# A change to a kernel

A Trainium2 kernel in raw Bass. Each change is traced through the code before it is run; then its result is given, and at the end why.

## The inputs

From the reference program:

~~~python
kernel_name = 'mk_xattn_seq_d1_seqx_r4_edb9d5'
~~~

The reference program's inputs, by name, type and shape:

~~~text
x: float32 [8, 256, 256]
ctx_1024: float32 [8, 256, 256]
mask_BxSxS2_fk0: float32 [8, 256, 256]
L0_xattn_Wq: float32 [256, 256]
L0_xattn_bq: float32 [256]
L0_xattn_Wk: float32 [256, 256]
L0_xattn_bk: float32 [256]
L0_xattn_Wv: float32 [256, 256]
L0_xattn_bv: float32 [256]
L0_xattn_Wo: float32 [256, 256]
L0_xattn_bo: float32 [256]
L0_xattn_Wg: float32 [256, 256]
L0_xattn_bg: float32 [256]
L0_xattn_W1: float32 [1024, 256]
L0_xattn_b1: float32 [1024]
L0_xattn_W2: float32 [256, 1024]
L0_xattn_b2: float32 [256]
L0_xattn_g1: float32 [256]
L0_xattn_be1: float32 [256]
L0_xattn_g2: float32 [256]
L0_xattn_be2: float32 [256]
~~~

## The kernel

This version passes the check below. Parts that the changes do not touch are left out, as marked.

~~~python
from contextlib import ExitStack
import concourse.bass as bass
from concourse import mybir
F32 = mybir.dt.float32
F16 = mybir.dt.float16
BF16 = mybir.dt.bfloat16
ALU = mybir.AluOpType
ACT = mybir.ActivationFunctionType
P = 128
BATCHES, S, D = 8, 256, 256
HEADS = 16
HD = D // HEADS
FF = 1024
NT = S // P
NK = D // P
NF = FF // P
UNITS = NF // 2
# ... lines 18 to 20 left out
SCALE = HD ** -0.5
GROUP = 4
GROUPS = HEADS // GROUP
COLS = P // GROUP
T_LAG = 2
SM_RING = 4
PT_RING = 8
PARTS = 2
STACK = 80
# ... lines 30 to 37 stand in the diff
SLOT_LN1, SLOT_XT = 1, 3
SLOT_Q, SLOT_K = 5, 8
SLOT_X_BIAS = 4
SLOT_ON, SLOT_PROJ_O = 4, 6
SLOT_MASK = 11
SLOT_L2T = 9
# ... lines 44 to 49 stand in the diff
    scratch = nc.dram_tensor("qk_scratch", [2, 2, PARTS, D, S], F16, kind="Internal").ap()
    with ExitStack() as stack:
        def sb(name, shape, dt=F32):
            return stack.enter_context(nc.sbuf_tensor(name, shape, dt))
        def bank(name):
            return stack.enter_context(nc.psum_tensor(name, [P, 512], F32))
        def sem(name):
            return stack.enter_context(nc.semaphore(name))
# ... lines 58 to 65 stand in the diff
        w1_lo = sb("w1_lo", [P, NK, FF], BF16)
        w2_hi = sb("w2_hi", [P, NF, D], F16)
        w2_lo = sb("w2_lo", [P, NF, D], BF16)
# ... lines 69 to 74 stand in the diff
        bv_wide = sb("bv_wide", [P, NK, P])
        minus_half = sb("minus_half", [P, NT])
        bog = sb("bog", [P, D])
        bias_t2 = sb("bias_t2", [P, D])
        x_in = [sb(f"x_in{p}", [P, NT, D]) for p in range(2)]
# ... lines 80 to 82 left out
        xn = sb("xn", [P, NT, D])
        xT = [sb(f"xT{q}", [P, NK, S], F16) for q in range(PARTS)]
        qk_parts = sb("qk_parts", [P, 2, PARTS, NK, S], F16)
        q_stack = [sb(f"q_stack{p}", [STACK, HEADS, S], F16) for p in range(2)]
        k_stack = [sb(f"k_stack{p}", [STACK, HEADS, S], F16) for p in range(2)]
        v_cols = [sb(f"v_cols{p}", [P, NT, HEADS, COLS]) for p in range(2)]
# ... lines 89 to 95 left out
        o_norm = sb("o_norm", [P, NT, HEADS, HD])
# ... lines 97 to 99 left out
        x_res = [sb(f"x_res{p}", [P, NT, D]) for p in range(2)]
        x_bias = sb("x_bias", [P, NT, D])
        t2 = sb("t2", [P, NT, D])
        t2_b2 = sb("t2_b2", [P, NT, D])
# ... lines 104 to 106 left out
        tn = sb("tn", [P, NT, D])
        tT = [sb(f"tT{q}", [P, NK, S], F16) for q in range(PARTS)]
        relu32 = sb("relu32", [P, 2, 2, S])
        hid = [sb(f"hid{q}", [P, NF, S], F16) for q in range(PARTS)]
        y = sb("y", [P, NT, D])
        score_bank = [bank(f"score_bank{n}") for n in range(2)]
        turn_bank = [bank(f"turn_bank{n}") for n in range(2)]
        av_bank = bank("av_bank")
        lin = [bank(f"lin{n}") for n in range(3)]
        def halves(t):
            return t[:, :].rearrange("p (h c) -> p h c", h=2)
# ... lines 118 to 125 stand in the diff
        res_loaded = [sem(f"res_loaded{p}") for p in range(2)]
        scratch_written = sem("scratch_written")
# ... lines 128 to 137 stand in the diff
        q_ready, q_hi, q_split = sem("q_ready"), sem("q_hi"), sem("q_split")
        k_ready, k_hi, k_split = sem("k_ready"), sem("k_hi"), sem("k_split")
        v_ready, v_copied = sem("v_ready"), sem("v_copied")
        mask_ready = sem("mask_ready")
        scores_ready, max_done, sub_done = sem("scores_ready"), sem("max_done"), sem("sub_done")
        turned, exp_done, av_ready, av_copied = sem("turned"), sem("exp_done"), sem("av_ready"), sem("av_copied")
        ot_ready, recip_done, o_done = sem("ot_ready"), sem("recip_done"), sem("o_done")
        on_ready, on_hi, on_split = sem("on_ready"), sem("on_hi"), sem("on_split")
        ctx_hi, ctx_split, x_bias_done = sem("ctx_hi"), sem("ctx_split"), sem("x_bias_done")
        proj_ready, t2_done, t2_b2_done = sem("proj_ready"), sem("t2_done"), sem("t2_b2_done")
        st2_done, mv2_done, var2_done = sem("st2_done"), sem("mv2_done"), sem("var2_done")
        rstd2_done, tn_done = sem("rstd2_done"), sem("tn_done")
        l2t_ready, l2t_hi, l2t_split = sem("l2t_ready"), sem("l2t_hi"), sem("l2t_split")
        f1_ready, f1_hi, f1_relu, f1_split = sem("f1_ready"), sem("f1_hi"), sem("f1_relu"), sem("f1_split")
        f2_ready, y_done = sem("f2_ready"), sem("y_done")
# ... lines 153 to 161 left out
            step(BATCHES // 2, 1, False, False, True)
        def batch(tensor, j, p, back):
            return tensor[j + (p - back) // 2, (p - back) % 2]
        def behind(i, h, lag, has_b, has_c):
            return (i - 1, h - lag, has_b) if h >= lag else (i - 2, HEADS + h - lag, has_c)
# ... lines 167 to 180 stand in the diff
                if has_a:
# ... lines 182 to 188 stand in the diff
                        sp.sem_inc(sp_passed, 1)
                    sp.dma_start(mask_in[p][:, :, :], batch(mask_t, j, p, 0)).then_inc(mask_loaded[p], 16)
# ... lines 191 to 213 stand in the diff
                                         ).then_inc(stacked[p], 16)
            run_steps(sp, step)
        @block.tensor
        def _(pe):
            def turn(dst, src):
                for k in range(2):
                    for t in range(2):
                        last = pe.transpose(dst[:, k, t * P:(t + 1) * P], src[:, t, k * P:(k + 1) * P],
                                            ident[:, :])
                return last
            def product(dst, left, right, start, stop, open_group=False):
                pairs = ((0, 0), (1, 0), (0, 1))
                for n, (a, b) in enumerate(pairs):
# ... lines 227 to 252 stand in the diff
                last.then_inc(late_mm, 1)
            def scores(b, h, p):
                if h == 0:
                    pe.wait_ge(stacked[p], nth_of_parity(b, p, 16 * 8))
                if not isinstance(b, int) or b * HEADS + h >= 2:
                    pe.wait_ge(max_done, b * HEADS * NT + (h - 1) * NT)
                for t in range(NT):
                    last = pe.matmul(halves(score_bank[h % 2])[:, t, :], q_stack[p][:, h, t * P:(t + 1) * P],
                                     k_stack[p][:, h, :], start=True, stop=True)
                last.then_inc(scores_ready, 1)
            def turn_scores(b, h):
                pe.wait_ge(sub_done, b * HEADS + h + 1)
                if not isinstance(b, int) or b * HEADS + h >= 2:
                    pe.wait_ge(exp_done, b * HEADS + h - 1)
                turn(halves(turn_bank[h % 2]), masked[:, h % SM_RING, :, :]).then_inc(turned, 1)
            def apply_v(b, g, p):
# ... lines 269 to 271 left out
                if not isinstance(b, int) or b * GROUPS + g >= 1:
                    pe.wait_ge(av_copied, b * GROUPS + g)
                for t in range(NT):
                    for j in range(GROUP):
                        h = g * GROUP + j
                        last = pe.matmul(av_bank[j * COLS:(j + 1) * COLS, 0:S], v_cols[p][:, t, h, :],
                                         probsT[:, h % PT_RING, t, :], start=t == 0, stop=t == NT - 1,
                                         skip_group_check=True)
                last.then_inc(av_ready, 1)
            def project(bank_, w):
                for m in range(NK):
                    for k in range(NK):
                        last = product(halves(bank_)[:, m, :],
                                       [t[:, w, k, m * P:(m + 1) * P] for t in (w_hi, w_lo)],
                                       [xT[0][:, k, :], xT[1][:, k, :]], k == 0, k == NK - 1)
                return last
            def step(j, p, has_a, has_b, has_c):
                i = 2 * j + p
# ... lines 290 to 297 stand in the diff
                    tb, th, present = behind(i, h, T_LAG, has_b, has_c)
                    if present:
                        turn_scores(tb, th)
                    if h % GROUP == T_LAG % GROUP:
                        tb, th, present = behind(i, h, T_LAG + GROUP, has_b, has_c)
# ... lines 303 to 309 stand in the diff
                                last = product(halves(v_bank)[:, t, :],
                                               [z[:, k, t * P:(t + 1) * P] for z in xT],
                                               [w_hi[:, WV, k, :], w_lo[:, WV, k, :]], k == 0, k == NK - 1)
                        last.then_inc(v_ready, 1)
                    if has_c and h in SLOT_OT:
                        u = SLOT_OT.index(h)
# ... lines 316 to 322 left out
                        dst = ot_bank[u][:, :].rearrange("p (t g c) -> p t g c", t=NT, g=2)
                        for g in range(2):
                            for t in range(NT):
                                last = pe.transpose(dst[:, t, g, :],
                                                    oT_wide[:, 2 * u + g, t * P:(t + 1) * P], ident[:, :])
                        last.then_inc(ot_ready, 1)
# ... lines 329 to 335 stand in the diff
                                    [w_hi[:, WG, k, :], w_lo[:, WG, k, :]], t == 0 and k == 0, False,
                                    open_group=True)
                    if has_a and h == SLOT_XT:
                        if isinstance(i, int) and i == 0:
                            pe.wait_ge(eye_in, 16)
                        pe.wait_ge(xn_done, (i + 1) * NT)
# ... lines 342 to 348 stand in the diff
                        turn(halves(on_bank), o_norm[:, :, :, :].rearrange("p t h d -> p t (h d)")
# ... lines 350 to 356 stand in the diff
                        pe.wait_ge(on_split, c + 1)
                        for t in range(NT):
                            for k in range(NK):
                                last = product(halves(proj_bank)[:, t, :], [z[:, k, t * P:(t + 1) * P] for z in oT],
                                               [w_hi[:, WO, k, :], w_lo[:, WO, k, :]], False, k == NK - 1,
# ... lines 362 to 376 stand in the diff
                        if u == 3:
                            pe.wait_ge(f1_relu, c * NF + 2)
                        for half in range(2):
                            m = 2 * u + half
                            for k in range(NK):
                                last = product(halves(f1_bank[u])[:, half, :],
                                               [w[:, k, m * P:(m + 1) * P] for w in (w1_hi, w1_lo)],
                                               [tT[0][:, k, :], tT[1][:, k, :]], k == 0, k == NK - 1)
                        last.then_inc(f1_ready, 1)
                    if has_c and h in SLOT_F2:
# ... lines 387 to 392 stand in the diff
                                    last = product(halves(f2_bank)[:, t, :], [z[:, k, t * P:(t + 1) * P] for z in hid],
                                                   [w2_hi[:, k, :], w2_lo[:, k, :]],
                                                   k == 0 and t == 0, k == NF - 1, open_group=True)
# ... lines 396 to 420 stand in the diff
                c = i - 2
                for h in range(HEADS):
                    tb, th, present = behind(i, h, T_LAG, has_b, has_c)
                    if present:
                        act.wait_ge(turned, tb * HEADS + th + 1)
                        if not isinstance(tb, int) or tb * HEADS + th >= PT_RING:
# ... lines 427 to 429 left out
                    if h % GROUP == T_LAG % GROUP:
                        tb, th, present = behind(i, h, T_LAG + GROUP, has_b, has_c)
                        if present:
                            g = th // GROUP
                            act.wait_ge(av_ready, tb * GROUPS + g + 1)
                            act.copy(oT_wide[:, g, :], av_bank[:, 0:S]).then_inc(av_copied, 1)
                    if has_c and h == SLOT_ON:
                        act.wait_ge(on_ready, c + 1)
                        act.copy(oT[0][:, :, :], halves(on_bank)).then_inc(on_hi, 1)
                    if has_a and h == SLOT_XT:
                        act.wait_ge(xt_ready, i + 1)
                        act.copy(xT[0][:, :, :], halves(xt_bank)).then_inc(xt_hi, 1)
                    for slot, kind, ready, bank_, hi in ((SLOT_Q, 0, q_ready, q_bank, q_hi),
                                                         (SLOT_K, 1, k_ready, k_bank, k_hi)):
# ... lines 444 to 452 stand in the diff
                                               ACT.Identity, bias=bias).then_inc(hi, 1)
                    if has_c and h == SLOT_L2T:
                        act.wait_ge(l2t_ready, c + 1)
                        act.copy(tT[0][:, :, :], halves(l2t_bank)).then_inc(l2t_hi, 1)
                    if has_c and h in SLOT_F1:
                        u = SLOT_F1.index(h)
# ... lines 459 to 461 left out
                        for half in range(2):
                            m = 2 * u + half
                            act.activation(relu32[:, u % 2, half, :], halves(f1_bank[u])[:, half, :], ACT.Relu,
                                           bias=bias_h[:, m:m + 1]).then_inc(f1_relu, 1)
                        act.wait_ge(f1_relu, c * NF + 2 * u + 2)
                        act.copy(hid[0][:, 2 * u:2 * u + 2, :], relu32[:, u % 2, :, :]).then_inc(f1_hi, 1)
                    if has_b and h == SLOT_CTX:
                        act.wait_ge(ctx_loaded[q], nth_of_parity(i - 1, q, 16))
                        act.copy(cT[0][:, :, :], ctx_in[q][:, :, :]).then_inc(ctx_hi, 1)
# ... lines 471 to 479 stand in the diff
                    act.wait_ge(late_done, 1)
                if has_c:
                    act.wait_ge(y_done, c + 1)
                    act.dma_start(batch(out_t, j, p, 2), y[:, :, :]).then_inc(y_free, 16)
            run_steps(act, step)
            act.wait_ge(y_free, (BATCHES + 1) * 16)
        @block.vector
        def _(dve):
            def moments(src, stats, mv, var, sems, b):
# ... lines 489 to 491 left out
                for t in range(NT):
                    dve.wait_ge(st_done, b * NT + t + 1)
                    dve.sem_inc(dve_passed, 1)
                    dve.bn_aggr(mv[:, t, :], stats[:, t, :]).then_inc(mv_done, 1)
                dve.wait_ge(mv_done, (b + 1) * NT)
                dve.tensor_scalar(var[:, :], mv[:, :, 1], EPS, None, ALU.add).then_inc(var_done, 1)
            def normalize(src, mv, rstd, dst, rstd_done, done, b):
                dve.wait_ge(rstd_done, b + 1)
# ... lines 500 to 536 stand in the diff
                dve.wait_ge(hi_sem, count)
                dve.tensor_tensor(dst, halves(bank_), hi, ALU.subtract).then_inc(split, 1)
            def step(j, p, has_a, has_b, has_c):
                i = 2 * j + p
                q = 1 - p
                c = i - 2
                for h in range(HEADS + 1):
                    s = h - 1
                    if has_c and s in SLOT_OT:
                        u = SLOT_OT.index(s)
                        wide = ot_bank[u][:, :].rearrange("p (t h c) -> p t h c", t=NT, c=COLS)
                        heads = slice(u * HEADS // 2, (u + 1) * HEADS // 2)
                        dve.wait_ge(ot_ready, c * 2 + u + 1)
                        dve.reciprocal(recip[:, :, heads], wide[:, :, :, HD]).then_inc(recip_done, 1)
                        dve.wait_ge(recip_done, c * 2 + u + 1)
                        dve.tensor_tensor(o_norm[:, :, heads, :], wide[:, :, :, 0:HD],
                                          recip[:, :, heads].unsqueeze(3).to_broadcast([P, NT, HEADS // 2, HD]),
                                          ALU.mult).then_inc(o_done, 1)
                    if has_c and s == SLOT_ON:
# ... lines 556 to 561 stand in the diff
                        dve.tensor_tensor(t2[:, :, :], halves(proj_bank), x_bias[:, :, :],
                                          ALU.add).then_inc(t2_done, 1)
                        dve.wait_ge(t2_done, c + 1)
                        moments(t2, stats2, mv2, var2, (st2_done, mv2_done, var2_done), c)
                    if has_c and s == SLOT_PROJ_O + 1:
                        normalize(t2, mv2, rstd2, tn, rstd2_done, tn_done, c)
# ... lines 568 to 573 stand in the diff
                                dve.scalar_tensor_tensor(qk_parts[:, kind, 1, m, :], halves(bank_)[:, m, :],
                                                         bias, qk_parts[:, kind, 0, m, :],
                                                         ALU.add, ALU.subtract).then_inc(split, 1)
                    if has_c and s == SLOT_L2T:
                        low_part(tT[1][:, :, :], l2t_bank, tT[0][:, :, :], l2t_hi, c + 1, l2t_split)
                    if has_c and s in SLOT_F1:
                        u = SLOT_F1.index(s)
                        dve.wait_ge(f1_hi, c * UNITS + u + 1)
                        dve.tensor_tensor(hid[1][:, 2 * u:2 * u + 2, :], relu32[:, u % 2, :, :],
                                          hid[0][:, 2 * u:2 * u + 2, :], ALU.subtract).then_inc(f1_split, 1)
                    if has_b and s == SLOT_CTX:
                        dve.wait_ge(ctx_hi, i)
                        dve.tensor_tensor(cT[1][:, :, :], ctx_in[q][:, :, :], cT[0][:, :, :],
                                          ALU.subtract).then_inc(ctx_split, 1)
                    if h < HEADS and has_b:
# ... lines 589 to 593 left out
                        if not isinstance(b, int) or b * HEADS + h >= SM_RING:
                            dve.wait_ge(turned, b * HEADS + h + 1 - SM_RING)
                        dve.sem_inc(dve_passed, 1)
                        for t in range(NT):
                            dve.tensor_tensor_reduce(masked[:, ring, t, :], halves(score_bank[h % 2])[:, t, :],
                                                     mask_bias[q][:, t, :], 1.0, LOWEST, ALU.add, ALU.max,
                                                     top[:, ring, t:t + 1]).then_inc(max_done, 1)
                    if has_a and h == SLOT_LN1 and not (isinstance(i, int) and i == 0):
                        dve.wait_ge(x_loaded[p], nth_of_parity(i, p, 16))
                        moments(x_in[p], stats1, mv1, var1, (st1_done, mv1_done, var1_done), i)
                    if has_a and h == SLOT_LN1 + 1 and not (isinstance(i, int) and i == 0):
                        dve.wait_ge(xt_ready, i)
                        normalize(x_in[p], mv1, rstd1, xn, rstd1_done, xn_done, i)
                    if has_a and h == SLOT_MASK:
# ... lines 608 to 613 stand in the diff
                    dve.wait_ge(y_free, (c + 1) * 16)
# ... lines 615 to 620 stand in the diff
            pool.memset(minus_half[:, :], -0.5).then_inc(half_set, 1)
            def inverse_root(rstd, var, var_done, rstd_done, b):
# ... lines 623 to 644 stand in the diff
                i = 2 * j + p
                c = i - 2
                for h in range(HEADS):
                    sb_, sh, present = behind(i, h, 1, has_b, has_c)
                    if present:
                        ring = sh % SM_RING
                        pool.wait_ge(max_done, (sb_ * HEADS + sh + 1) * NT)
                        pool.tensor_tensor(masked[:, ring, :, :], masked[:, ring, :, :],
                                           top[:, ring, :].unsqueeze(2).to_broadcast([P, NT, S]),
# ... lines 654 to 660 stand in the diff
                        inverse_root(rstd1, var1, var1_done, rstd1_done, i)
                    if has_c and h == SLOT_PROJ_O + 1:
                        inverse_root(rstd2, var2, var2_done, rstd2_done, c)
                    if has_c and h == SLOT_T2_B2:
# ... lines 665 to 672 stand in the diff
    import concourse.bacc as bacc
    from concourse.bass_utils import run_bass_kernel_spmd
    a = {k.replace("L0_xattn_", ""): np.asarray(v) for k, v in inputs.items()}
    def columns(v):
        return v.reshape(-1, P).T
    arrays = {
# ... lines 679 to 682 left out
        "W1T": a["W1"].T, "W2T": a["W2"].T,
        "cols": np.concatenate([columns(a[n]) for n in ("g1", "be1", "bq", "bk", "bv", "g2", "be2", "b1")], axis=1),
        "rows": np.stack([a["bo"], a["bg"], a["b2"]]),
# ... lines 686 to 689 left out
    args = [nc.dram_tensor(k, v.shape, mybir.dt.from_np(v.dtype), kind="ExternalInput").ap()
            for k, v in arrays.items()]
    args.append(nc.dram_tensor("out", (BATCHES, S, D), F32, kind="ExternalOutput").ap())
# ... lines 693 to 695 left out
~~~

## The check

Each version is built for the chip and then run in the instruction-level simulator with its race detector on. The run must end, and the outputs must be finite and agree with the reference within bounds. A version can fail by a data race, a semaphore race, a deadlock, NaN or inf, wrong values, a read of memory that it has not written, or a refusal by the build. The simulator fills memory that was never written with NaN and refuses most reads of bytes that still belong to an earlier tile.

## Change 1, to the kernel above

~~~diff
--- before.py
+++ after.py
@@ -30,8 +30,11 @@
 Q_PARTS = (0, 0, 1, 1)
 K_PARTS = (0, 1, 0, 1)
 C_G1, C_BE1, C_B, C_G2, C_BE2, C_B1 = 0, 2, 4, 10, 12, 14
+H_COL = 8
 N_COLS = 22
-WQ, WK, WV, WO, WG = range(5)
+WQ, WK, WV, WO, WG, W1, W2 = range(7)
+PARTS_DONE = {WQ: NK, WK: 2 * NK, WV: 3 * NK, W1: 4 * NK, WO: 4 * NK + 1, WG: 4 * NK + 2, W2: 4 * NK + 4}
+W2_HALVES = [slice(n * NF // 2, (n + 1) * NF // 2) for n in range(2)]
 SLOT_V = 0
 SLOT_OT = (1, 3)
 SLOT_PROJ_CTX = (1, 2)
@@ -44,6 +47,7 @@
 SLOT_F1 = (10, 11, 12, 13)
 SLOT_F2 = {13: (0,), 14: (1,), 15: (2, 3)}
 SLOT_T2_B2 = 12
+SLOT_OG_PARTS, SLOT_W2_PARTS = 9, (11, 13)
 SLOT_CTX = 13
 def build(nc, x, ctxT, mask, wqT, wkT, wvT, woT, wgT, w1T, w2T, cols, rows, eye, out):
     x_t, mask_t, ctx_t, out_t = (v.rearrange("(j e) (t p) d -> j e p t d", e=2, p=P) for v in (x, mask, ctxT, out))
@@ -58,8 +62,6 @@
         w_raw = sb("w_raw", [P, 5, NK, D])
         w1_raw = sb("w1_raw", [P, NK, FF])
         w2_raw = sb("w2_raw", [P, NF, D])
-        w_scaled = sb("w_scaled", [P, 3, NK, D])
-        w1_scaled = sb("w1_scaled", [P, NK, FF])
         w_hi = sb("w_hi", [P, 5, NK, D], F16)
         w_lo = sb("w_lo", [P, 5, NK, D], BF16)
         w1_hi = sb("w1_hi", [P, NK, FF], F16)
@@ -69,6 +71,7 @@
         col = sb("col", [P, N_COLS])
         row = sb("row", [P, 3, D])
         ident = sb("ident", [P, P])
+        gain_q = sb("gain_q", [P, NK])
         bias_qkv = sb("bias_qkv", [P, 6])
         bias_q = sb("bias_q", [P, 2])
         bias_h = sb("bias_h", [P, NF])
@@ -118,8 +121,10 @@
         v_bank, ot_bank, proj_bank, xt_bank = lin[2], [lin[0], lin[2]], lin[1], lin[0]
         q_bank, on_bank, k_bank, l2t_bank = lin[0], lin[2], lin[0], lin[2]
         f1_bank, f2_bank = [lin[1], lin[0], lin[2], lin[1]], lin[0]
+        first_k_bank = lin[1]
         cols_in, eye_in, rows_in = sem("cols_in"), sem("eye_in"), sem("rows_in")
-        qkv_in, og_in, w1_in, w2_in = sem("qkv_in"), sem("og_in"), sem("w1_in"), sem("w2_in")
+        qkv_in = [sem(f"{n}_in") for n in ("wq", "wk", "wv")]
+        og_in, w1_in, w2_in = sem("og_in"), sem("w1_in"), sem("w2_in")
         x_loaded = [sem(f"x_loaded{p}") for p in range(2)]
         mask_loaded = [sem(f"mask_loaded{p}") for p in range(2)]
         ctx_loaded = [sem(f"ctx_loaded{p}") for p in range(2)]
@@ -128,10 +133,9 @@
         stacked = [sem(f"stacked{p}") for p in range(2)]
         y_free = sem("y_free")
         dve_passed, sp_passed = sem("dve_passed"), sem("sp_passed")
-        w_scaled_done, w_hi_done, w_lo_done = sem("w_scaled_done"), sem("w_hi_done"), sem("w_lo_done")
-        wx_hi_done, wx_lo_done, w1_scaled_done = sem("wx_hi_done"), sem("wx_lo_done"), sem("w1_scaled_done")
+        gain_done, w_hi_done, w_lo_done = sem("gain_done"), sem("w_hi_done"), sem("w_lo_done")
         bias_mm, bias_done, late_mm, late_done = sem("bias_mm"), sem("bias_done"), sem("late_mm"), sem("late_done")
-        zeroed, half_set = sem("zeroed"), sem("half_set")
+        v_zeroed, q_zeroed, k_zeroed, half_set = sem("v_zeroed"), sem("q_zeroed"), sem("k_zeroed"), sem("half_set")
         st1_done, mv1_done, var1_done = sem("st1_done"), sem("mv1_done"), sem("var1_done")
         rstd1_done, xn_done = sem("rstd1_done"), sem("xn_done")
         xt_ready, xt_hi, xt_split = sem("xt_ready"), sem("xt_hi"), sem("xt_split")
@@ -167,14 +171,21 @@
         block = stack.enter_context(nc.Block())
         @block.sync
         def _(sp):
+            def load_weight(n, w, loaded):
+                sp.dma_start(w_raw[:, n, :, :], w.rearrange("(k p) n -> p k n", p=P)).then_inc(loaded, 16)
+            sp.dma_start(x_in[0][:, :, :], x_t[0, 0]).then_inc(x_loaded[0], 16)
             sp.dma_start(col[:, :], cols).then_inc(cols_in, 16)
-            sp.dma_start(x_in[0][:, :, :], x_t[0, 0]).then_inc(x_loaded[0], 16)
-            for n, w in ((WQ, wqT), (WK, wkT), (WV, wvT)):
-                sp.dma_start(w_raw[:, n, :, :], w.rearrange("(k p) n -> p k n", p=P)).then_inc(qkv_in, 16)
+            load_weight(WQ, wqT, qkv_in[WQ])
             sp.dma_start(ident[:, :], eye).then_inc(eye_in, 16)
-            for n, w in ((WO, woT), (WG, wgT)):
-                sp.dma_start(w_raw[:, n, :, :], w.rearrange("(k p) n -> p k n", p=P)).then_inc(og_in, 16)
-            sp.dma_start(row[:, :, :], rows.partition_broadcast(P)).then_inc(rows_in, 16)
+            load_weight(WK, wkT, qkv_in[WK])
+            load_weight(WV, wvT, qkv_in[WV])
+            sp.dma_start(w1_raw[:, :, :], w1T.rearrange("(k p) n -> p k n", p=P)).then_inc(w1_in, 16)
+            sp.dma_start(x_in[1][:, :, :], x_t[0, 1]).then_inc(x_loaded[1], 16)
+            def late_loads():
+                load_weight(WO, woT, og_in)
+                load_weight(WG, wgT, og_in)
+                sp.dma_start(row[:, :, :], rows.partition_broadcast(P)).then_inc(rows_in, 16)
+                sp.dma_start(w2_raw[:, :, :], w2T.rearrange("(k p) n -> p k n", p=P)).then_inc(w2_in, 16)
             def step(j, p, has_a, has_b, has_c):
                 i = 2 * j + p
                 q = 1 - p
@@ -182,7 +193,6 @@
                     if not isinstance(i, int) or i >= 2:
                         sp.wait_ge(xn_done, (i - 1) * NT)
                         sp.sem_inc(sp_passed, 1)
-                    if not isinstance(i, int) or i >= 1:
                         sp.dma_start(x_in[p][:, :, :], batch(x_t, j, p, 0)).then_inc(x_loaded[p], 16)
                     if not isinstance(i, int) or i >= 2:
                         sp.wait_ge(mask_ready, i - 1)
@@ -191,23 +201,21 @@
                 if has_b:
                     sp.dma_start(ctx_in[q][:, :, :], batch(ctx_t, j, p, 1)).then_inc(ctx_loaded[q], 16)
                     sp.dma_start(x_res[q][:, :, :], batch(x_t, j, p, 1)).then_inc(res_loaded[q], 16)
+                if isinstance(i, int) and i == 1:
+                    late_loads()
                 if has_a:
                     if not isinstance(i, int) or i >= 2:
                         sp.wait_ge(stacked[p], nth_of_parity(i - 2, p, 16 * 8))
                         sp.sem_inc(sp_passed, 1)
                         sp.wait_ge(scores_ready, (i - 1) * HEADS)
                         sp.sem_inc(sp_passed, 1)
-                    sp.wait_ge(q_split, (i + 1) * NK)
-                    sp.sem_inc(sp_passed, 1)
-                    sp.dma_start(scratch[p, 0].rearrange("t (k p) s -> p t k s", p=P),
-                                 qk_parts[:, 0, :, :, :]).then_inc(scratch_written, 16)
-                    sp.wait_ge(k_split, (i + 1) * NK)
-                    sp.sem_inc(sp_passed, 1)
-                    sp.dma_start(scratch[p, 1].rearrange("t (k p) s -> p t k s", p=P),
-                                 qk_parts[:, 1, :, :, :]).then_inc(scratch_written, 16)
-                    sp.wait_ge(scratch_written, (i + 1) * 32)
-                    sp.sem_inc(sp_passed, 1)
-                    for kind, dst, parts in ((0, q_stack[p], Q_PARTS), (1, k_stack[p], K_PARTS)):
+                    for kind, split, dst, parts in ((0, q_split, q_stack[p], Q_PARTS), (1, k_split, k_stack[p], K_PARTS)):
+                        sp.wait_ge(split, (i + 1) * NK)
+                        sp.sem_inc(sp_passed, 1)
+                        sp.dma_start(scratch[p, kind].rearrange("t (k p) s -> p t k s", p=P),
+                                     qk_parts[:, kind, :, :, :]).then_inc(scratch_written, 16)
+                        sp.wait_ge(scratch_written, i * 32 + (kind + 1) * 16)
+                        sp.sem_inc(sp_passed, 1)
                         for n, part in enumerate(parts):
                             sp.dma_start(dst[n * HD:(n + 1) * HD, :, :],
                                          scratch[p, kind, part].rearrange("(h r) s -> r h s", r=HD)
@@ -227,26 +235,23 @@
                     last = pe.matmul(dst, left[a], right[b], start=start and n == 0,
                                      stop=stop and n == len(pairs) - 1, skip_group_check=open_group)
                 return last
-            def bias_qkv_products():
-                pe.wait_ge(cols_in, 16)
-                pe.wait_ge(qkv_in, 48)
-                for w in range(3):
-                    for m in range(NK):
-                        for k in range(NK):
-                            last = pe.matmul(lin[1][:, 2 * w + m:2 * w + m + 1],
-                                             w_raw[:, w, k, m * P:(m + 1) * P],
-                                             col[:, C_BE1 + k:C_BE1 + k + 1], start=k == 0, stop=k == NK - 1)
-                last.then_inc(bias_mm, 1)
-            def late_bias_products():
+            def shift_products(w, column, features, shift):
+                for m in range(features // P):
+                    for k in range(NK):
+                        last = pe.matmul(lin[2][:, column + m:column + m + 1], w[:, k, m * P:(m + 1) * P],
+                                         col[:, shift + k:shift + k + 1], start=k == 0, stop=k == NK - 1)
+                return last
+            def project_shift(w):
+                pe.wait_ge(qkv_in[w], 16)
+                return shift_products(w_raw[:, w, :, :], w * NK, D, C_BE1)
+            def late_shifts():
+                pe.wait_ge(bias_done, 3)
+                project_shift(WV)
                 pe.wait_ge(w1_in, 16)
-                pe.wait_ge(k_split, NK)
-                for m in range(NF):
-                    for k in range(NK):
-                        last = pe.matmul(lin[0][:, m:m + 1], w1_raw[:, k, m * P:(m + 1) * P],
-                                         col[:, C_BE2 + k:C_BE2 + k + 1], start=k == 0, stop=k == NK - 1)
-                last.then_inc(late_mm, 1)
+                shift_products(w1_raw, H_COL, FF, C_BE2).then_inc(late_mm, 1)
+            def output_of_v_bias():
                 pe.wait_ge(og_in, 32)
-                pe.wait_ge(bias_done, 3)
+                pe.wait_ge(late_done, 3)
                 for k in range(NK):
                     last = pe.matmul(lin[1][:, 0:D], bv_wide[:, k, :], w_raw[:, WO, k, :],
                                      start=k == 0, stop=k == NK - 1)
@@ -290,8 +295,8 @@
                 q = 1 - p
                 c = i - 2
                 if isinstance(i, int) and i == 1:
-                    pe.wait_ge(late_done, 3)
-                    pe.wait_ge(zeroed, 8)
+                    pe.wait_ge(q_zeroed, 1)
+                    pe.wait_ge(k_zeroed, 3)
                 for h in range(HEADS):
                     if has_b:
                         scores(i - 1, h, q)
@@ -303,7 +308,10 @@
                         if present:
                             apply_v(tb, th // GROUP, q if h >= T_LAG + GROUP else p)
                     if has_b and h == SLOT_V:
-                        if not isinstance(i, int) or i >= 2:
+                        if isinstance(i, int) and i == 1:
+                            pe.wait_ge(w_lo_done, PARTS_DONE[WV])
+                            pe.wait_ge(late_done, 2)
+                        else:
                             pe.wait_ge(v_copied, i - 1)
                         for t in range(NT):
                             for k in range(NK):
@@ -329,7 +337,8 @@
                     if has_c and h in SLOT_PROJ_CTX:
                         t = SLOT_PROJ_CTX.index(h)
                         if t == 0:
-                            pe.wait_ge(wx_lo_done, 2)
+                            pe.wait_ge(w_lo_done, PARTS_DONE[WG])
+                            pe.wait_ge(late_done, 5)
                             pe.wait_ge(ctx_split, c + 1)
                         for k in range(NK):
                             product(halves(proj_bank)[:, t, :], [z[:, k, t * P:(t + 1) * P] for z in cT],
@@ -342,7 +351,7 @@
                         if has_c:
                             pe.wait_ge(o_done, c * 2 + 1)
                         elif i >= 1:
-                            pe.wait_ge(k_split, i * NK)
+                            pe.wait_ge(q_split, i * NK)
                         turn(halves(xt_bank), xn[:, :, :]).then_inc(xt_ready, 1)
                     if has_c and h == SLOT_ON:
                         pe.wait_ge(o_done, (c + 1) * 2)
@@ -350,7 +359,9 @@
                              ).then_inc(on_ready, 1)
                     if has_a and h == SLOT_Q:
                         if isinstance(i, int) and i == 0:
-                            pe.wait_ge(w_lo_done, 3)
+                            pe.wait_ge(cols_in, 16)
+                            project_shift(WQ).then_inc(bias_mm, 1)
+                            pe.wait_ge(w_lo_done, PARTS_DONE[WQ])
                         pe.wait_ge(xt_split, i + 1)
                         project(q_bank, WQ).then_inc(q_ready, 1)
                     if has_c and h == SLOT_PROJ_O:
@@ -362,15 +373,19 @@
                                                open_group=True)
                         last.then_inc(proj_ready, 1)
                     if has_a and h == SLOT_K:
-                        pe.wait_ge(q_split, (i + 1) * NK)
-                        project(k_bank, WK).then_inc(k_ready, 1)
+                        if isinstance(i, int) and i == 0:
+                            pe.wait_ge(bias_done, 1)
+                            project_shift(WK).then_inc(bias_mm, 1)
+                            pe.wait_ge(w_lo_done, PARTS_DONE[WK])
+                        else:
+                            pe.wait_ge(q_split, (i + 1) * NK)
+                        project(first_k_bank if isinstance(i, int) and i == 0 else k_bank, WK).then_inc(k_ready, 1)
                     if has_c and h == SLOT_L2T:
                         pe.wait_ge(tn_done, (c + 1) * NT)
                         turn(halves(l2t_bank), tn[:, :, :]).then_inc(l2t_ready, 1)
                     if has_c and h in SLOT_F1:
                         u = SLOT_F1.index(h)
                         if u == 0:
-                            pe.wait_ge(wx_lo_done, 4)
                             pe.wait_ge(l2t_split, c + 1)
                         if u == 1 and has_a:
                             pe.wait_ge(k_split, (i + 1) * NK)
@@ -387,6 +402,8 @@
                         for u in SLOT_F2[h]:
                             pe.wait_ge(f1_split, c * UNITS + u + 1)
                             if u == 0:
+                                pe.wait_ge(w_lo_done, PARTS_DONE[W2])
+                            if u == 0:
                                 pe.wait_ge(f1_relu, c * NF + 4)
                             for t in range(NT):
                                 for k in (2 * u, 2 * u + 1):
@@ -396,25 +413,35 @@
                             if u == UNITS - 1:
                                 last.then_inc(f2_ready, 1)
                 if isinstance(i, int) and i == 0:
-                    late_bias_products()
-            bias_qkv_products()
+                    late_shifts()
+                if isinstance(i, int) and i == 1:
+                    output_of_v_bias()
             run_steps(pe, step)
         @block.scalar
         def _(act):
             act.sem_inc(y_free, 16)
-            act.dma_start(w1_raw[:, :, :], w1T.rearrange("(k p) n -> p k n", p=P)).then_inc(w1_in, 16)
-            act.dma_start(w2_raw[:, :, :], w2T.rearrange("(k p) n -> p k n", p=P)).then_inc(w2_in, 16)
-            for w in range(3):
-                act.wait_ge(w_scaled_done, (w + 1) * NK)
-                act.copy(w_hi[:, w, :, :], w_scaled[:, w, :, :]).then_inc(w_hi_done, 1)
+            def scaled_high(hi, raw, gain):
+                for k in range(NK):
+                    act.activation(hi[:, k, :], raw[:, k, :], ACT.Copy, scale=gain[:, k:k + 1]).then_inc(w_hi_done, 1)
+            act.wait_ge(cols_in, 16)
+            act.wait_ge(gain_done, 1)
+            for w in (WQ, WK):
+                act.wait_ge(qkv_in[w], 16)
+                scaled_high(w_hi[:, w, :, :], w_raw[:, w, :, :], gain_q if w == WQ else col[:, C_G1:C_G1 + NK])
             def late_weights():
-                act.wait_ge(og_in, 32)
-                for w in (WO, WG):
-                    act.copy(w_hi[:, w, :, :], w_raw[:, w, :, :]).then_inc(wx_hi_done, 1)
-                act.wait_ge(w1_scaled_done, NK)
-                act.copy(w1_hi[:, :, :], w1_scaled[:, :, :]).then_inc(wx_hi_done, 1)
-                act.wait_ge(w2_in, 16)
-                act.copy(w2_hi[:, :, :], w2_raw[:, :, :]).then_inc(wx_hi_done, 1)
+                act.wait_ge(qkv_in[WV], 16)
+                scaled_high(w_hi[:, WV, :, :], w_raw[:, WV, :, :], col[:, C_G1:C_G1 + NK])
+                act.wait_ge(w1_in, 16)
+                scaled_high(w1_hi, w1_raw, col[:, C_G2:C_G2 + NK])
+            def later_weights(h):
+                if h == SLOT_OG_PARTS:
+                    act.wait_ge(og_in, 32)
+                    for w in (WO, WG):
+                        act.copy(w_hi[:, w, :, :], w_raw[:, w, :, :]).then_inc(w_hi_done, 1)
+                if h in SLOT_W2_PARTS:
+                    tiles = W2_HALVES[SLOT_W2_PARTS.index(h)]
+                    act.wait_ge(w2_in, 16)
+                    act.copy(w2_hi[:, tiles, :], w2_raw[:, tiles, :]).then_inc(w_hi_done, 1)
             def step(j, p, has_a, has_b, has_c):
                 i = 2 * j + p
                 q = 1 - p
@@ -444,9 +471,11 @@
                         if has_a and h == slot:
                             act.wait_ge(ready, i + 1)
                             if isinstance(i, int) and i == 0:
-                                act.wait_ge(bias_done, 2)
+                                act.wait_ge(bias_done, (2, 3)[kind])
                             if not isinstance(i, int) or i >= 1:
                                 act.wait_ge(scratch_written, i * 32)
+                            if isinstance(i, int) and i == 0 and kind == 1:
+                                bank_ = first_k_bank
                             for m in range(NK):
                                 bias = (bias_q[:, m:m + 1], bias_qkv[:, NK + m:NK + m + 1])[kind]
                                 act.activation(qk_parts[:, kind, 0, m, :], halves(bank_)[:, m, :],
@@ -471,9 +500,11 @@
                     if has_b and h == SLOT_V:
                         act.wait_ge(v_ready, i)
                         if isinstance(i, int) and i == 1:
-                            act.wait_ge(zeroed, 4)
+                            act.wait_ge(v_zeroed, 4)
                         act.copy(v_cols[q][:, :, :, 0:HD],
                                  halves(v_bank).rearrange("p t (h d) -> p t h d", d=HD)).then_inc(v_copied, 1)
+                    if isinstance(i, int) and i == 1:
+                        later_weights(h)
                 if isinstance(i, int) and i == 0:
                     late_weights()
                 if isinstance(i, int) and i == 1:
@@ -500,37 +531,57 @@
                 for t in range(NT):
                     dve.tensor_scalar(dst[:, t, :], src[:, t, :], mv[:, t, 0:1], rstd[:, t:t + 1],
                                       ALU.subtract, ALU.mult).then_inc(done, 1)
-            dve.wait_ge(cols_in, 16)
-            dve.wait_ge(qkv_in, 48)
-            for w in range(3):
-                for k in range(NK):
-                    gain = col[:, C_G1 + k:C_G1 + k + 1]
-                    dve.tensor_scalar(w_scaled[:, w, k, :], w_raw[:, w, k, :], gain,
-                                      SCALE if w == WQ else 1.0, ALU.mult, ALU.mult).then_inc(w_scaled_done, 1)
+            dve.memset(q_stack[0][len(Q_PARTS) * HD:STACK, :, :], 0.0).then_inc(q_zeroed, 1)
             dve.wait_ge(x_loaded[0], 16)
             moments(x_in[0], stats1, mv1, var1, (st1_done, mv1_done, var1_done), 0)
+            dve.wait_ge(cols_in, 16)
+            dve.tensor_scalar(gain_q[:, :], col[:, C_G1:C_G1 + NK], SCALE, None, ALU.mult).then_inc(gain_done, 1)
             normalize(x_in[0], mv1, rstd1, xn, rstd1_done, xn_done, 0)
-            for w in range(3):
-                dve.wait_ge(w_hi_done, w + 1)
-                dve.tensor_tensor(w_lo[:, w, :, :], w_scaled[:, w, :, :], w_hi[:, w, :, :],
-                                  ALU.subtract).then_inc(w_lo_done, 1)
-            dve.wait_ge(bias_mm, 1)
-            dve.tensor_tensor(bias_qkv[:, :], lin[1][:, 0:6], col[:, C_B:C_B + 6], ALU.add).then_inc(bias_done, 1)
-            dve.wait_ge(bias_done, 1)
-            dve.tensor_scalar(bias_q[:, :], bias_qkv[:, 0:2], SCALE, None, ALU.mult).then_inc(bias_done, 1)
-            dve.tensor_copy(bv_wide[:, :, :], bias_qkv[:, 4:6].unsqueeze(2).to_broadcast([P, NK, P])
-                            ).then_inc(bias_done, 1)
+            def scaled_low(w, lo, raw, hi, gain):
+                for k in range(NK):
+                    dve.wait_ge(w_hi_done, PARTS_DONE[w] - NK + k + 1)
+                    dve.scalar_tensor_tensor(lo[:, k, :], raw[:, k, :], gain[:, k:k + 1], hi[:, k, :],
+                                             ALU.mult, ALU.subtract).then_inc(w_lo_done, 1)
+            def project_low(w):
+                scaled_low(w, w_lo[:, w, :, :], w_raw[:, w, :, :], w_hi[:, w, :, :],
+                           gain_q if w == WQ else col[:, C_G1:C_G1 + NK])
+            def shift_bias(kind):
+                dve.wait_ge(bias_mm, kind + 1)
+                here = slice(kind * NK, (kind + 1) * NK)
+                dve.tensor_tensor(bias_qkv[:, here], lin[2][:, here], col[:, C_B + kind * NK:C_B + (kind + 1) * NK],
+                                  ALU.add).then_inc(bias_done, 1)
+                if kind == 0:
+                    dve.wait_ge(bias_done, 1)
+                    dve.tensor_scalar(bias_q[:, :], bias_qkv[:, here], SCALE, None, ALU.mult).then_inc(bias_done, 1)
+            dve.wait_ge(gain_done, 1)
+            project_low(WQ)
             def late_setup():
-                dve.wait_ge(w1_in, 16)
-                for k in range(NK):
-                    dve.tensor_scalar(w1_scaled[:, k, :], w1_raw[:, k, :], col[:, C_G2 + k:C_G2 + k + 1],
-                                      None, ALU.mult).then_inc(w1_scaled_done, 1)
+                project_low(WV)
                 dve.wait_ge(late_mm, 1)
-                dve.tensor_tensor(bias_h[:, :], lin[0][:, 0:NF], col[:, C_B1:C_B1 + NF],
+                dve.tensor_tensor(bias_h[:, :], lin[2][:, H_COL:H_COL + NF], col[:, C_B1:C_B1 + NF],
                                   ALU.add).then_inc(late_done, 1)
+                dve.tensor_tensor(bias_qkv[:, 2 * NK:3 * NK], lin[2][:, 2 * NK:3 * NK],
+                                  col[:, C_B + 2 * NK:C_B + 3 * NK], ALU.add).then_inc(late_done, 1)
+                dve.wait_ge(late_done, 2)
+                dve.tensor_copy(bv_wide[:, :, :], bias_qkv[:, 2 * NK:3 * NK].unsqueeze(2).to_broadcast([P, NK, P])
+                                ).then_inc(late_done, 1)
+                scaled_low(W1, w1_lo, w1_raw, w1_hi, col[:, C_G2:C_G2 + NK])
+            def later_low_parts(s):
+                if s == SLOT_OG_PARTS:
+                    for w in (WO, WG):
+                        dve.wait_ge(w_hi_done, PARTS_DONE[w])
+                        dve.tensor_tensor(w_lo[:, w, :, :], w_raw[:, w, :, :], w_hi[:, w, :, :],
+                                          ALU.subtract).then_inc(w_lo_done, 1)
+                if s in SLOT_W2_PARTS:
+                    n = SLOT_W2_PARTS.index(s)
+                    tiles = W2_HALVES[n]
+                    dve.wait_ge(w_hi_done, PARTS_DONE[W2] - 1 + n)
+                    dve.tensor_tensor(w2_lo[:, tiles, :], w2_raw[:, tiles, :], w2_hi[:, tiles, :],
+                                      ALU.subtract).then_inc(w_lo_done, 1)
+            def residual_bias():
                 dve.wait_ge(rows_in, 16)
                 dve.tensor_tensor(bog[:, :], row[:, 0, :], row[:, 1, :], ALU.add).then_inc(late_done, 1)
-                dve.wait_ge(late_done, 2)
+                dve.wait_ge(late_done, 4)
                 dve.wait_ge(late_mm, 2)
                 dve.tensor_tensor(bias_t2[:, :], lin[1][:, 0:D], bog[:, :], ALU.add).then_inc(late_done, 1)
             def low_part(dst, bank_, hi, hi_sem, count, split):
@@ -556,6 +607,9 @@
                         low_part(oT[1][:, :, :], on_bank, oT[0][:, :, :], on_hi, c + 1, on_split)
                     if has_a and s == SLOT_XT:
                         low_part(xT[1][:, :, :], xt_bank, xT[0][:, :, :], xt_hi, i + 1, xt_split)
+                        if isinstance(i, int) and i == 0:
+                            project_low(WK)
+                            shift_bias(0)
                     if has_c and s == SLOT_PROJ_O:
                         dve.wait_ge(proj_ready, c + 1)
                         dve.wait_ge(x_bias_done, c + 1)
@@ -568,6 +622,9 @@
                     for slot, kind, bank_, hi, split in ((SLOT_Q, 0, q_bank, q_hi, q_split),
                                                          (SLOT_K, 1, k_bank, k_hi, k_split)):
                         if has_a and s == slot:
+                            if isinstance(i, int) and i == 0 and kind == 1:
+                                shift_bias(1)
+                                bank_ = first_k_bank
                             dve.wait_ge(hi, (i + 1) * NK)
                             for m in range(NK):
                                 bias = (bias_q[:, m:m + 1], bias_qkv[:, NK + m:NK + m + 1])[kind]
@@ -608,6 +665,8 @@
                         dve.wait_ge(mask_loaded[p], nth_of_parity(i, p, 16))
                         dve.tensor_scalar(mask_bias[p][:, :, :], mask_in[p][:, :, :], 1.0, MASKED,
                                           ALU.subtract, ALU.mult).then_inc(mask_ready, 1)
+                    if isinstance(i, int) and i == 1:
+                        later_low_parts(s)
                 if has_c:
                     dve.wait_ge(f2_ready, c + 1)
                     dve.wait_ge(t2_b2_done, c + 1)
@@ -615,6 +674,8 @@
                     dve.tensor_tensor(y[:, :, :], halves(f2_bank), t2_b2[:, :, :], ALU.add).then_inc(y_done, 1)
                 if isinstance(i, int) and i == 0:
                     late_setup()
+                if isinstance(i, int) and i == 1:
+                    residual_bias()
             run_steps(dve, step)
         @block.gpsimd
         def _(pool):
@@ -623,22 +684,18 @@
                 pool.wait_ge(var_done, b + 1)
                 pool.tensor_tensor(rstd[:, :], var[:, :], minus_half[:, :], ALU.pow).then_inc(rstd_done, 1)
             pool.wait_ge(half_set, 1)
+            def zero_rows(t):
+                pool.memset(t[len(Q_PARTS) * HD:STACK, :, :], 0.0).then_inc(k_zeroed, 1)
+            zero_rows(k_stack[0])
+            pool.wait_ge(k_zeroed, 1)
             inverse_root(rstd1, var1, var1_done, rstd1_done, 0)
             for p in range(2):
-                pool.memset(v_cols[p][:, :, :, HD:HD + 1], 1.0).then_inc(zeroed, 1)
-                pool.memset(v_cols[p][:, :, :, HD + 1:COLS], 0.0).then_inc(zeroed, 1)
-            pool.wait_ge(zeroed, 4)
-            for p in range(2):
-                for t in (q_stack[p], k_stack[p]):
-                    pool.memset(t[len(Q_PARTS) * HD:STACK, :, :], 0.0).then_inc(zeroed, 1)
-            pool.wait_ge(zeroed, 8)
-            def late_weights():
-                for n, (lo, full, hi) in enumerate(
-                        [(w_lo[:, w, :, :], w_raw[:, w, :, :], w_hi[:, w, :, :]) for w in (WO, WG)]
-                        + [(w1_lo[:, :, :], w1_scaled[:, :, :], w1_hi[:, :, :]),
-                           (w2_lo[:, :, :], w2_raw[:, :, :], w2_hi[:, :, :])]):
-                    pool.wait_ge(wx_hi_done, n + 1)
-                    pool.tensor_tensor(lo, full, hi, ALU.subtract).then_inc(wx_lo_done, 1)
+                pool.memset(v_cols[p][:, :, :, HD:HD + 1], 1.0).then_inc(v_zeroed, 1)
+                pool.memset(v_cols[p][:, :, :, HD + 1:COLS], 0.0).then_inc(v_zeroed, 1)
+            pool.wait_ge(v_zeroed, 4)
+            zero_rows(q_stack[1])
+            zero_rows(k_stack[1])
+            pool.wait_ge(k_zeroed, 3)
             def rows_over_tiles(r):
                 return r.unsqueeze(1).to_broadcast([P, NT, D])
             def step(j, p, has_a, has_b, has_c):
@@ -654,7 +711,7 @@
                                            ALU.subtract).then_inc(sub_done, 1)
                     if has_c and h == SLOT_X_BIAS:
                         pool.wait_ge(res_loaded[p], nth_of_parity(c, p, 16))
-                        pool.wait_ge(late_done, 3)
+                        pool.wait_ge(late_done, 5)
                         pool.tensor_tensor(x_bias[:, :, :], x_res[p][:, :, :], rows_over_tiles(bias_t2[:, :]),
                                            ALU.add).then_inc(x_bias_done, 1)
                     if has_a and h == SLOT_LN1 and not (isinstance(i, int) and i == 0):
@@ -665,8 +722,6 @@
                         pool.wait_ge(t2_done, c + 1)
                         pool.tensor_tensor(t2_b2[:, :, :], t2[:, :, :], rows_over_tiles(row[:, 2, :]),
                                            ALU.add).then_inc(t2_b2_done, 1)
-                if isinstance(i, int) and i == 0:
-                    late_weights()
             run_steps(pool, step)
 def kernel(**inputs):
     import numpy as np
~~~

### Trace

1. Hunks in order.
   - Constants: H_COL, W1, W2, PARTS_DONE (WQ 2, WK 4, WV 6, W1 8, WO 9, WG 10, W2 12 with NK=2), W2_HALVES, SLOT_OG_PARTS=9, SLOT_W2_PARTS=(11,13).
   - Buffers: w_scaled and w1_scaled go; gain_q [P,2] comes.
   - Banks and semaphores: first_k_bank=lin[1]; qkv_in becomes three; gain_done, v_zeroed, q_zeroed, k_zeroed.
   - SP: new load order, x_in[1] in the preamble, late_loads in step 1, q and k scratch trips one after the other.
   - PE: shift products in lin[2], output_of_v_bias moved to the end of step 1, new waits.
   - ACT: scaled_high builds the high parts, later_weights in step 1.
   - DVE: scaled_low, shift_bias, later_low_parts, residual_bias.
   - Pool: only zeroing remains of the weight work.

2. Do the w_hi_done counts agree with PARTS_DONE? ACT increments per k: WQ 1,2; WK 3,4 in the preamble; late_weights WV 5,6 and W1 7,8 after step 0; later_weights at h=9 WO 9, WG 10; h=11 and 13 give 11, 12. DVE waits `PARTS_DONE[w] - NK + k + 1`: WQ 1,2; WK 3,4; WV 5,6; W1 7,8. W2 waits `PARTS_DONE[W2] - 1 + n` = 11, 12. They agree.

3. w_lo_done: DVE emits WQ (preamble) 2, WK at s=3 of step 0 4, WV 6 and W1 8 in late_setup, WO 9, WG 10, W2 11 and 12. PE waits 2 before Q, 4 before K, 6 before V, 10 at `t == 0` of PROJ_CTX, 12 before F2. The removed `wx_lo_done, 4` before F1 guarded w1_lo; w_lo_done ≥ 10 at h=1 covers 8. Every reader is covered, and each semaphore has one incrementing engine.

4. Are the values right? `act.activation(hi, raw, ACT.Copy, scale=gain[:, k:k+1])` gives fp16(raw·g). The low part is `scalar_tensor_tensor(lo, raw, gain, hi, mult, subtract)` = raw·g − hi, the operand order of the surviving qk_parts call. gain_q = g1·SCALE, SCALE = 0.25. An ACTIVATE may take a [128,1] pointer scale per the Trainium skill's ScalarE page, and bias stays the default. gain_q is ready for ACT by `gain_done, 1`, for DVE by its own wait; col by cols_in. Legal and equal to the old product.

5. lin[2] in step 0. At h=5 PE waits cols_in and qkv_in[0], writes columns 0:2, bias_mm=1. DVE at s=3 reads 0:2 after `bias_mm, 1`, bias_done=1, then bias_q after its own wait, bias_done=2. Can PE write the bank while DVE reads? At h=8 PE waits `bias_done, 1` before columns 2:4. DVE shift_bias(1) reads after bias_mm 2, bias_done=3. late_shifts waits 3, writes 4:6 and 8:16, late_mm=1. DVE reads both (late_done 1, 2). V at step 1 h=0 waits `late_done, 2`. No overlap. Each column's pair is start then accumulate with no other start between, so cleared bits hurt nothing, as the PSUM page describes.

6. Can step 0 deadlock? DVE at s=3: xT low, project_low(WK) (needs only ACT's preamble), then bias_mm 1. PE reaches h=5's project_shift before waiting xt_split, with xt_ready long given. ACT at h=5 waits q_ready 1 and bias_done 2. DVE s=5 waits q_hi. PE h=8 needs bias_done 1 and w_lo_done 4, both past. ACT h=8 waits k_ready 1 and bias_done 3; DVE s=8 does shift_bias(1) before `hi`. The chain runs. Before it, normalize needs rstd1, which Pool gives after half_set, k_zeroed 1 and var1_done.

7. first_k_bank. PE writes lin[1] without waiting q_split; Q sits in lin[0], so that is separate. ACT and DVE both reassign bank_ at i=0, kind 1. The next lin[1] writer is output_of_v_bias at the end of step 1. What orders it after DVE's k read? scores(0,0) waits stacked[0] 128, whose k DMAs follow SP's k_split wait. Closed. At step 1 XT, the wait becomes `q_split, i * NK` = 2: lin[0] last held Q. Later K uses lin[0], but then has_c takes the o_done branch; ot_bank[0]'s guard lies in lines left out and unchanged.

8. late_done: bias_h 1, V bias 2, bv_wide 3 (DVE waits 2 first), bog 4, bias_t2 5. output_of_v_bias waits 3 and og_in 32; its tail increments late_mm to 2. residual_bias waits late_mm 2. PROJ_CTX waits 5 before overwriting lin[1]; Pool waits 5 before bias_t2, which also orders row[:,2]. ACT's remaining `late_done, 1` covers bias_h.

9. Step 1 cycles. SP reaches late_loads after ctx loads, needing only step 0's splits. ACT at h=9 waits og_in; DVE in its iteration h=10 waits w_hi_done 9, 10. ACT up to h=9 needs PE to h=9: scores(0,9) waits max_done 16, heads 0..7, and K waits q_split 4 from s=5. DVE has passed these. The same spacing holds for 11 and 13. late_setup needs late_mm 1, whose PE waits are bias_done 3, WV and W1 loads: all free of scores.

10. SP scratch. Waits are i·32+16 after q and i·32+32 after k. At i=0: 16, 32; at i=1: 48, 64. The earlier DMA is always complete before the next is issued, so no two in-flight DMAs can share a count. ACT's `scratch_written, i*32` still covers both kinds of the previous trip. og_in is waited only at the full 32.

11. x_in[1]: the preamble gives x_loaded[1]=16, matching i=1's wait; the loop load starts at i=2 behind xn_done (i−1)·2. The stacks: DVE zeroes q_stack[0] rows 64:80, Pool k_stack[0], q_stack[1], k_stack[1] (k_zeroed 1..3). PE waits q_zeroed 1 and k_zeroed 3; the stack DMAs write rows 0:64. v_zeroed 4 guards ACT's v copy. No unwritten byte is read.

12. Weighing. SBUF shrinks by about 14 KiB per partition. No fault appears in counts, banks or order. Riskiest access is first_k_bank against output_of_v_bias on lin[1], closed by `pe.wait_ge(stacked[p], ...)`; next is the shared lin[2], closed by `pe.wait_ge(bias_done, 1)`, `pe.wait_ge(bias_done, 3)` and `pe.wait_ge(late_done, 2)`. The residual doubt is the builder's treatment of Copy with a pointer scale. The forecast is a pass.

Verdict before the run: it passes the check (chance of passing: 87 in 100).

### Result

The version passed the check.

## Why change 1 passed

A near version failed with a data race:

~~~text
PsumBankConflict: PSUM bank conflict (core 0): PE WRITE(lin2) and the earlier DVE READ(lin2) both use PSUM bank 7, partitions 0-31, and nothing orders them: the earlier instruction is DVE instruction #15 and engine PE is only synchronized with DVE instructions through #12.
Prior Instruction I-2626 : DVE TensorTensor wait:S[bias_mm]>=1 out=[dt.float32@bias_qkv_set:[[6, 128], [1, 2]]] in=[dt.float32@lin2_set:[[512, 128], [1, 2]], dt.float32@col_set+4:[[22, 128], [1, 2]]] op=AluOpType.add  update:S[bias_done]++1
[cut]
~~~

From that version to this one:

~~~diff
--- before.py
+++ after.py
@@ -246,4 +246,5 @@
                 return shift_products(w_raw[:, w, :, :], w * NK, D, C_BE1)
             def late_shifts():
+                pe.wait_ge(bias_done, 3)
                 project_shift(WV)
                 pe.wait_ge(w1_in, 16)
@@ -374,4 +375,5 @@
                     if has_a and h == SLOT_K:
                         if isinstance(i, int) and i == 0:
+                            pe.wait_ge(bias_done, 1)
                             project_shift(WK).then_inc(bias_mm, 1)
                             pe.wait_ge(w_lo_done, PARTS_DONE[WK])
@@ -664,4 +666,6 @@
                         dve.tensor_scalar(mask_bias[p][:, :, :], mask_in[p][:, :, :], 1.0, MASKED,
                                           ALU.subtract, ALU.mult).then_inc(mask_ready, 1)
+                    if isinstance(i, int) and i == 1:
+                        later_low_parts(s)
                 if has_c:
                     dve.wait_ge(f2_ready, c + 1)
@@ -669,6 +673,4 @@
                     dve.wait_ge(y_free, (c + 1) * 16)
                     dve.tensor_tensor(y[:, :, :], halves(f2_bank), t2_b2[:, :, :], ALU.add).then_inc(y_done, 1)
-                    if isinstance(i, int) and i == 1:
-                        later_low_parts(s)
                 if isinstance(i, int) and i == 0:
                     late_setup()
~~~

The place most easily broken is `lin[2]`. `shift_products` puts the Q, K and V shifts in columns 0:2, 2:4 and 4:6 of one bank, while DVE's `shift_bias(0)` reads 0:2. Disjoint columns do not help: the Trainium skill's PSUM page states that two engines in the same bank and quadrant at once collide, so the order must be by bank.

At i = 0 the K slot skips `pe.wait_ge(q_split, (i + 1) * NK)`. What orders PE behind the read is `pe.wait_ge(bias_done, 1)`, which that read itself increments.

The near version lacks this line. Its message names a PE write of `lin2` against the DVE TensorTensor that waits on bias_mm>=1 and updates bias_done, which is `shift_bias(0)`. The write is very likely the WK shift: PE was synchronized only through DVE #12, and the wait on `w_lo_done` for WK, whose DVE instructions directly precede that read, comes only after `project_shift(WK)`.

In the same way `pe.wait_ge(bias_done, 3)` puts the V shift and the `H_COL` columns behind `shift_bias(1)`; a failure without that line alone was not run. V's projection into the bank waits for `late_done` 2, by which both late reads are done.

On a chip. No chip run of this version is shown, and a pass in the simulator leaves that open.

The trace in hindsight. The forecast was right. Step 5 decided it: it asked whether PE can write the bank while DVE reads, and closed that with `bias_done, 1`, `bias_done, 3` and `late_done, 2`. The near version's message confirms that the first of these is needed. The PARTS_DONE counts, the `late_done` sequence to 5, the scratch waits 16, 32, 48, 64 and the 14 KiB saved all recount. Step 7 left the guard of `ot_bank[0]` to lines left out. Step 12's doubt about Copy with a pointer scale is settled for the build and the simulator. Step 12 ranked `first_k_bank` above the shared `lin[2]`, while the failure shown lies in the latter.

To carry over. When small products that another engine reads are spread over time in one PSUM bank and quadrant, check that each later TensorE write is ordered behind the earlier reader, for example by a wait for that reader's own increment, even where the columns differ.
